# conv0 phase: routing constants moved from the Activation queue to the SP queue among the weight loads, with the matching Vector wait and copy moved

A Trainium2 kernel in raw Bass, reviewed for correctness before it was run.

## The reference

~~~python
import numpy as np
import jax
import jax.numpy as jnp
def _softmax(x, axis=-1):
    return jax.nn.softmax(x, axis=axis)
def _gelu(x):
    return jax.nn.gelu(x, approximate=True)
def _silu(x):
    return jax.nn.silu(x)
def _sigmoid(x):
    return jax.nn.sigmoid(x)
def _layernorm(x, axis=-1, eps=1e-05):
    m = jnp.mean(x, axis=axis, keepdims=True)
    v = jnp.var(x, axis=axis, keepdims=True)
    return (x - m) / jnp.sqrt(v + eps)
def _scatter_add(tgt, idx, src, axis=0):
    return tgt.at[idx].add(src)
def _segment_sum(src, seg, n):
    return jax.ops.segment_sum(src, seg, n)
kernel_name = 'mk_metaformer_d2_conv_nchw512_r4_e0ccdc'
def setup_inputs(seed: int=0):
    np.random.seed(seed)
    _w = jnp.asarray
    def _rec_inputs():
        import jax
        import jax.numpy as jnp
        _gk = jax.random.key(seed)
        x = -0.0001329 + 0.9999 * jax.random.normal(jax.random.fold_in(_gk, 1), (16, 128, 24, 24), jnp.float32)
        return x
    x = _rec_inputs()
    def _L0_conv_setup():
        import jax, jax.numpy as jnp
        import numpy as np
        from jax import lax
        DW_HASH_CH = 1337
        DW_HASH_KH = 7919
        DW_HASH_KW = 2971
        DW_HASH_LAYER = 104729
        SIGN_HASH_A = 4099
        SIGN_HASH_B = 6151
        SIGN_HASH_C = 14887
        CHANNELS = 128
        KH, KW = (7, 7)
        CODEBOOK_SIZE = 1024
        LAYER_ID = 3
        STRIDE = (1, 1)
        PADDING = ((3, 3), (3, 3))
        def _hash_tables():
            ch = np.arange(CHANNELS).reshape(CHANNELS, 1, 1)
            kh = np.arange(KH).reshape(1, KH, 1)
            kw = np.arange(KW).reshape(1, 1, KW)
            idx = (ch * DW_HASH_CH + kh * DW_HASH_KH + kw * DW_HASH_KW + LAYER_ID * DW_HASH_LAYER) % CODEBOOK_SIZE
            bits = (ch * SIGN_HASH_A + kh * SIGN_HASH_B + kw * SIGN_HASH_C + LAYER_ID * (SIGN_HASH_A + 29)) % 2
            signs = bits.astype(np.float32) * 2.0 - 1.0
            return (jnp.asarray(idx), jnp.asarray(signs))
        _IDX, _SIGNS = _hash_tables()
        key = jax.random.key(seed)
        k1, k2 = jax.random.split(key)
        x = jax.random.normal(k1, (16, CHANNELS, 24, 24), dtype=jnp.float32)
        codebook = jax.random.normal(k2, (CODEBOOK_SIZE,), dtype=jnp.float32) * 0.01
        bias = jnp.zeros((CHANNELS,), dtype=jnp.float32)
        return {'x': x, 'codebook': codebook, 'bias': bias}
    _L0_conv_all = _L0_conv_setup()
    _L0_conv_in = {k: v for k, v in _L0_conv_all.items() if k in ('codebook', 'bias')}
    del _L0_conv_all
    def _L0_ffn_setup():
        import jax, jax.numpy as jnp
        import numpy as np
        D_MODEL = 128
        D_FF = 512
        NUM_EXPERTS = 8
        TOP_K = 2
        key = jax.random.key(seed)
        k_x, k_g, k_w1, k_w2 = jax.random.split(key, 4)
        x = jax.random.normal(k_x, (8, 1024, D_MODEL), dtype=jnp.float32)
        Wg = jax.random.normal(k_g, (D_MODEL, NUM_EXPERTS), dtype=jnp.float32) * (1.0 / np.sqrt(D_MODEL))
        W1 = jax.random.normal(k_w1, (NUM_EXPERTS, D_MODEL, D_FF), dtype=jnp.float32) * (1.0 / np.sqrt(D_MODEL))
        W2 = jax.random.normal(k_w2, (NUM_EXPERTS, D_FF, D_MODEL), dtype=jnp.float32) * (1.0 / np.sqrt(D_FF))
        return {'x': x, 'Wg': Wg, 'W1': W1, 'W2': W2}
    _L0_ffn_all = _L0_ffn_setup()
    _L0_ffn_in = {k: v for k, v in _L0_ffn_all.items() if k in ('Wg', 'W1', 'W2')}
    del _L0_ffn_all
    def _L1_conv_setup():
        import jax, jax.numpy as jnp
        from jax import lax
        import numpy as np
        UP = 2
        DOWN = 2
        PADDING = (11, 10, 11, 10)
        GAIN = float(np.sqrt(2.0))
        SLOPE = 0.2
        CLAMP = 256.0
        UP_TAPS = 12
        IN_CUTOFF = 8.0
        OUT_CUTOFF = 8.0
        IN_HALF_WIDTH = 6.0
        OUT_HALF_WIDTH = 6.0
        TEMP_FS = 32.0
        def _design_lowpass(numtaps, cutoff, width, fs):
            nyq = fs / 2.0
            atten = 2.285 * (numtaps - 1) * np.pi * (width / nyq) + 7.95
            if atten > 50.0:
                beta = 0.1102 * (atten - 8.7)
            elif atten > 21.0:
                beta = 0.5842 * (atten - 21.0) ** 0.4 + 0.07886 * (atten - 21.0)
            else:
                beta = 0.0
            m = np.arange(numtaps) - (numtaps - 1) / 2.0
            c = cutoff / nyq
            h = c * np.sinc(c * m)
            h = h * np.kaiser(numtaps, beta)
            h = h / np.sum(h)
            return h.astype(np.float32)
        def _upfirdn2d_sep(x, f, up, down, pad, gain):
            N, C, H, W = x.shape
            fr = f[::-1].astype(x.dtype)
            kH = fr.reshape(1, 1, -1, 1)
            kW = fr.reshape(1, 1, 1, -1)
            px0, px1, py0, py1 = pad
            xr = x.reshape(N * C, 1, H, W)
            xr = lax.conv_general_dilated(xr, kH, window_strides=(down, 1), padding=((py0, py1 + up - 1), (0, 0)), lhs_dilation=(up, 1))
            xr = lax.conv_general_dilated(xr, kW, window_strides=(1, down), padding=((0, 0), (px0, px1 + up - 1)), lhs_dilation=(1, up))
            Ho, Wo = (xr.shape[2], xr.shape[3])
            return xr.reshape(N, C, Ho, Wo) * gain
        key = jax.random.key(seed)
        k1, k2 = jax.random.split(key)
        x = jax.random.normal(k1, (8, 128, 16, 16), dtype=jnp.float32)
        bias = jax.random.normal(k2, (128,), dtype=jnp.float32) * 0.1
        up_filter = jnp.asarray(_design_lowpass(UP_TAPS, IN_CUTOFF, IN_HALF_WIDTH * 2, TEMP_FS))
        down_filter = jnp.asarray(_design_lowpass(UP_TAPS, OUT_CUTOFF, OUT_HALF_WIDTH * 2, TEMP_FS))
        return {'x': x, 'bias': bias, 'up_filter': up_filter, 'down_filter': down_filter}
    _L1_conv_all = _L1_conv_setup()
    _L1_conv_in = {k: v for k, v in _L1_conv_all.items() if k in ('bias', 'up_filter', 'down_filter')}
    del _L1_conv_all
    def _L1_ffn_setup():
        import jax, jax.numpy as jnp
        import numpy as np
        TOP_K = 2
        key = jax.random.key(seed)
        k0, k1, k2, k3, k4 = jax.random.split(key, 5)
        B, S, D, F, E = (1, 512, 128, 256, 8)
        scale = 0.02
        hidden_states = jax.random.normal(k0, (B, S, D), dtype=jnp.float32)
        router_w = jax.random.normal(k1, (D, E), dtype=jnp.float32) * scale
        w1 = jax.random.normal(k2, (E, D, F), dtype=jnp.float32) * scale
        w2 = jax.random.normal(k3, (E, F, D), dtype=jnp.float32) * scale
        w3 = jax.random.normal(k4, (E, D, F), dtype=jnp.float32) * scale
        return {'hidden_states': hidden_states, 'router_w': router_w, 'w1': w1, 'w2': w2, 'w3': w3}
    _L1_ffn_all = _L1_ffn_setup()
    _L1_ffn_in = {k: v for k, v in _L1_ffn_all.items() if k in ('router_w', 'w1', 'w2', 'w3')}
    del _L1_ffn_all
    return {'x': x, 'L0_conv_codebook': _L0_conv_in['codebook'], 'L0_conv_bias': _L0_conv_in['bias'], 'L0_ffn_Wg': _L0_ffn_in['Wg'], 'L0_ffn_W1': _L0_ffn_in['W1'], 'L0_ffn_W2': _L0_ffn_in['W2'], 'L1_conv_bias': _L1_conv_in['bias'], 'L1_conv_up_filter': _L1_conv_in['up_filter'], 'L1_conv_down_filter': _L1_conv_in['down_filter'], 'L1_ffn_router_w': _L1_ffn_in['router_w'], 'L1_ffn_w1': _L1_ffn_in['w1'], 'L1_ffn_w2': _L1_ffn_in['w2'], 'L1_ffn_w3': _L1_ffn_in['w3']}
def reference(x, L0_conv_codebook, L0_conv_bias, L0_ffn_Wg, L0_ffn_W1, L0_ffn_W2, L1_conv_bias, L1_conv_up_filter, L1_conv_down_filter, L1_ffn_router_w, L1_ffn_w1, L1_ffn_w2, L1_ffn_w3):
    import jax
    import jax.numpy as jnp
    def _L0_conv_ref(x, codebook, bias):
        import jax, jax.numpy as jnp
        import numpy as np
        from jax import lax
        DW_HASH_CH = 1337
        DW_HASH_KH = 7919
        DW_HASH_KW = 2971
        DW_HASH_LAYER = 104729
        SIGN_HASH_A = 4099
        SIGN_HASH_B = 6151
        SIGN_HASH_C = 14887
        CHANNELS = 128
        KH, KW = (7, 7)
        CODEBOOK_SIZE = 1024
        LAYER_ID = 3
        STRIDE = (1, 1)
        PADDING = ((3, 3), (3, 3))
        def _hash_tables():
            ch = np.arange(CHANNELS).reshape(CHANNELS, 1, 1)
            kh = np.arange(KH).reshape(1, KH, 1)
            kw = np.arange(KW).reshape(1, 1, KW)
            idx = (ch * DW_HASH_CH + kh * DW_HASH_KH + kw * DW_HASH_KW + LAYER_ID * DW_HASH_LAYER) % CODEBOOK_SIZE
            bits = (ch * SIGN_HASH_A + kh * SIGN_HASH_B + kw * SIGN_HASH_C + LAYER_ID * (SIGN_HASH_A + 29)) % 2
            signs = bits.astype(np.float32) * 2.0 - 1.0
            return (jnp.asarray(idx), jnp.asarray(signs))
        _IDX, _SIGNS = _hash_tables()
        weight = codebook[_IDX] * _SIGNS.astype(codebook.dtype)
        weight = weight[:, None, :, :]
        out = lax.conv_general_dilated(x, weight, window_strides=STRIDE, padding=PADDING, dimension_numbers=('NCHW', 'OIHW', 'NCHW'), feature_group_count=CHANNELS)
        return out + bias[None, :, None, None]
    def _L0_ffn_ref(x, Wg, W1, W2):
        import jax, jax.numpy as jnp
        import numpy as np
        D_MODEL = 128
        D_FF = 512
        NUM_EXPERTS = 8
        TOP_K = 2
        B, S, D = x.shape
        E = Wg.shape[-1]
        router_logits = jnp.einsum('bsd,de->bse', x, Wg)
        top_logits, top_idx = jax.lax.top_k(router_logits, TOP_K)
        top_w = jax.nn.softmax(top_logits, axis=-1)
        combine = jnp.sum(jax.nn.one_hot(top_idx, E, dtype=x.dtype) * top_w[..., None], axis=-2)
        xt = x.reshape(B * S, D)
        cw = combine.reshape(B * S, E)
        out = jnp.zeros_like(xt)
        for e in range(E):
            h = jax.nn.silu(xt @ W1[e]) @ W2[e]
            out = out + cw[:, e:e + 1] * h
        return out.reshape(B, S, D)
    def _L1_conv_ref(x, bias, up_filter, down_filter):
        import jax, jax.numpy as jnp
        from jax import lax
        import numpy as np
        UP = 2
        DOWN = 2
        PADDING = (11, 10, 11, 10)
        GAIN = float(np.sqrt(2.0))
        SLOPE = 0.2
        CLAMP = 256.0
        UP_TAPS = 12
        IN_CUTOFF = 8.0
        OUT_CUTOFF = 8.0
        IN_HALF_WIDTH = 6.0
        OUT_HALF_WIDTH = 6.0
        TEMP_FS = 32.0
        def _design_lowpass(numtaps, cutoff, width, fs):
            nyq = fs / 2.0
            atten = 2.285 * (numtaps - 1) * np.pi * (width / nyq) + 7.95
            if atten > 50.0:
                beta = 0.1102 * (atten - 8.7)
            elif atten > 21.0:
                beta = 0.5842 * (atten - 21.0) ** 0.4 + 0.07886 * (atten - 21.0)
            else:
                beta = 0.0
            m = np.arange(numtaps) - (numtaps - 1) / 2.0
            c = cutoff / nyq
            h = c * np.sinc(c * m)
            h = h * np.kaiser(numtaps, beta)
            h = h / np.sum(h)
            return h.astype(np.float32)
        def _upfirdn2d_sep(x, f, up, down, pad, gain):
            N, C, H, W = x.shape
            fr = f[::-1].astype(x.dtype)
            kH = fr.reshape(1, 1, -1, 1)
            kW = fr.reshape(1, 1, 1, -1)
            px0, px1, py0, py1 = pad
            xr = x.reshape(N * C, 1, H, W)
            xr = lax.conv_general_dilated(xr, kH, window_strides=(down, 1), padding=((py0, py1 + up - 1), (0, 0)), lhs_dilation=(up, 1))
            xr = lax.conv_general_dilated(xr, kW, window_strides=(1, down), padding=((0, 0), (px0, px1 + up - 1)), lhs_dilation=(1, up))
            Ho, Wo = (xr.shape[2], xr.shape[3])
            return xr.reshape(N, C, Ho, Wo) * gain
        y = _upfirdn2d_sep(x, up_filter, UP, 1, PADDING, float(UP * UP))
        y = y + bias[None, :, None, None]
        y = jnp.where(y >= 0, y, y * SLOPE) * GAIN
        y = jnp.clip(y, -CLAMP, CLAMP)
        y = _upfirdn2d_sep(y, down_filter, 1, DOWN, (0, 0, 0, 0), 1.0)
        return y
    def _L1_ffn_ref(hidden_states, router_w, w1, w2, w3):
        import jax, jax.numpy as jnp
        import numpy as np
        TOP_K = 2
        B, S, D = hidden_states.shape
        E = router_w.shape[1]
        x = hidden_states.reshape(-1, D)
        T = x.shape[0]
        router_logits = x @ router_w
        probs = jax.nn.softmax(router_logits.astype(jnp.float32), axis=-1)
        routing_weights, selected_experts = jax.lax.top_k(probs, TOP_K)
        routing_weights = routing_weights / routing_weights.sum(axis=-1, keepdims=True)
        routing_weights = routing_weights.astype(x.dtype)
        combine = jnp.zeros((T, E), dtype=x.dtype).at[jnp.arange(T)[:, None], selected_experts].add(routing_weights)
        gate = jax.nn.silu(jnp.einsum('td,edf->tef', x, w1))
        up = jnp.einsum('td,edf->tef', x, w3)
        h = gate * up * combine[:, :, None]
        out = jnp.einsum('tef,efd->td', h, w2)
        return out.reshape(B, S, D)
    def _gn(v, G=32, eps=1e-05):
        B_, C_, H_, W_ = v.shape
        g = v.reshape(B_, G, C_ // G, H_, W_)
        m = jnp.mean(g, axis=(2, 3, 4), keepdims=True)
        s = jnp.var(g, axis=(2, 3, 4), keepdims=True)
        return ((g - m) / jnp.sqrt(s + eps)).reshape(v.shape)
    def _ln_c(v, eps=1e-06):
        m = jnp.mean(v, axis=1, keepdims=True)
        s = jnp.var(v, axis=1, keepdims=True)
        return (v - m) / jnp.sqrt(s + eps)
    def _ln_t(v, eps=1e-05):
        m = jnp.mean(v, axis=-1, keepdims=True)
        s = jnp.var(v, axis=-1, keepdims=True)
        return (v - m) / jnp.sqrt(s + eps)
    def _to_tokens(v):
        B_, C_, H_, W_ = v.shape
        return v.reshape(B_, C_, H_ * W_).transpose(0, 2, 1)
    def _from_tokens(t, like):
        B_, C_, H_, W_ = like.shape
        return t.transpose(0, 2, 1).reshape(B_, C_, H_, W_)
    x = x + _L0_conv_ref(_ln_c(x), L0_conv_codebook, L0_conv_bias)
    t = _to_tokens(x)
    t = t + _L0_ffn_ref(_ln_t(t), L0_ffn_Wg, L0_ffn_W1, L0_ffn_W2)
    x = _from_tokens(t, x)
    x = x + _L1_conv_ref(_ln_c(x), L1_conv_bias, L1_conv_up_filter, L1_conv_down_filter)
    t = _to_tokens(x)
    t = t + _L1_ffn_ref(_ln_t(t), L1_ffn_router_w, L1_ffn_w1, L1_ffn_w2, L1_ffn_w3)
    x = _from_tokens(t, x)
    return x
_drawn_inputs = setup_inputs
def setup_inputs(seed=0):
    import zlib
    import numpy as np
    out = dict(_drawn_inputs(seed))
    spreads = {'L0_conv_bias': (0.0, 0.1)}
    factors = {'L1_ffn_router_w': 8.0, 'L1_ffn_w1': 8.0, 'L1_ffn_w2': 8.0, 'L1_ffn_w3': 8.0}
    for name, (base, spread) in spreads.items():
        noise = np.random.default_rng([zlib.crc32(name.encode()), seed]).standard_normal(out[name].shape)
        drawn = base * np.exp(spread * noise) if base else spread * noise
        out[name] = jnp.asarray(drawn.astype(out[name].dtype))
    for name, factor in factors.items():
        out[name] = (out[name] * factor).astype(out[name].dtype)
    return out
~~~

## The kernel before

This version passed the check below.

Parts that the change does not touch are left out, as marked.

~~~python
from contextlib import ExitStack, contextmanager
import numpy as np
import concourse.bass as bass
from concourse import mybir
F32 = mybir.dt.float32
F32R = mybir.dt.float32r
BF16 = mybir.dt.bfloat16
I32 = mybir.dt.int32
U32 = mybir.dt.uint32
ALU = mybir.AluOpType
ACT = mybir.ActivationFunctionType
AX = mybir.AxisListType
P = 128
IMAGES, SIDE = 16, 24
PIXELS = SIDE * SIDE
TOKENS = IMAGES * PIXELS
TILES = TOKENS // P
EXPERTS = 8
FF = 512
BLOCKS = 2 * TILES + EXPERTS
TABLE = BLOCKS + 8
REGION = TOKENS + P
SPARE = TABLE - 2 * TILES
PAY = 132
DEST, WEIGHT = P, P + 1
NORM_STEPS, PICK_STEPS, PLACE_STEPS = 3, 5, 4
CGS, CIN = 5, 26
CP = CGS * SIDE
LAST_CIN = P - CIN * (CGS - 1)
LAST_P = (CGS - 1) * SIDE
TAPS, HALO = 7, 3
WPAD = SIDE + 2 * HALO
NW = SIDE * IMAGES
KLEN = TAPS * CP
WRING, NRING = 4, 3
ROWS = 5
TPX = ROWS * SIDE
QT = 5
IG = 4
IMAGE_GROUPS = IMAGES // IG
GROUPS = IMAGE_GROUPS * QT
NC = IG * P
CHOICES = 2 * IG
ANSWERS = GROUPS * TPX * CHOICES
FIR = 12
UP = 58
PAIRS = UP // 2
PPX = 2 * UP
N_UP = 2 * ROWS + 4
N_DOWN = 2 * ROWS
GAIN = float(np.sqrt(2.0))
@contextmanager
def stage_semaphores(nc, prefix):
    taken = []
    def named(name):
        taken.append(nc.alloc_semaphore(name=prefix + name))
# ... lines 57 to 73 left out
def groups(eng, step, between=None):
# ... lines 75 to 78 left out
    with eng.Fori(1, IMAGE_GROUPS) as ig:
        for q in range(QT):
            step(ig, q)
def before(ig, q):
    if q:
        return ig, q - 1
    return None if isinstance(ig, int) and ig == 0 else (ig - 1, QT - 1)
class Chain:
    def __init__(self, eng, sem, base=0):
        self.eng, self.sem, self.base, self.n = eng, sem, base, 0
    def after(self, ins, beat=None):
        ins.then_inc(self.sem, 1)
        self.n += 1
        need(self.eng, self.sem, self.base + self.n, beat)
def conv0_phase(nc, io, r, xs, x):
    with ExitStack() as ctx:
        sb = lambda n, s, d=F32: ctx.enter_context(nc.sbuf_tensor(n, s, d))
        sem = ctx.enter_context(stage_semaphores(nc, ""))
        cen = sb("c0_cen", [P, NW, CIN])
        part, rstd = sb("c0_part", [P, NW]), sb("c0_rstd", [P, NW])
        wring = sb("c0_w", [P, WRING, KLEN])
        wh, wl = sb("c0_wh", [P, 2, KLEN], F32R), sb("c0_wl", [P, 2, KLEN], F32R)
        nrm = sb("c0_nrm", [P, NRING, IMAGE_GROUPS, WPAD, IG])
        ph, pl = sb("c0_ph", [P, 2, IMAGE_GROUPS, WPAD, IG], F32R), sb("c0_pl", [P, 2, IMAGE_GROUPS, WPAD, IG], F32R)
        bias, check, osign = sb("c0_bias", [P, CIN]), sb("c0_check", [P, NW]), sb("c0_osign", [P, 2])
        mean_w, before_f = sb("c0_meanw", [P, CP]), sb("before_f", [P, P])
        sq = r.x[:].rearrange("p g t c -> p (g t c)")[:, 0:NW * CIN].rearrange("p (n c) -> p n c", c=CIN)
        ps_stat = [ctx.enter_context(nc.psum_tensor(f"c0_ps{i}", [P, 512], F32)) for i in range(4)]
        ps = [ctx.enter_context(nc.psum_tensor(f"c0_acc{i}", [P, 512], F32)) for i in range(4)]
        mean_w_in, consts_in, route_consts, blank_in = sem("c0_mean_w_in"), sem("c0_consts_in"), sem("c0_route_consts"), sem("c0_blank_in")
        x_in = [sem(f"c0_x_in{i}") for i in range(4)]
        w_in = [sem(f"c0_w_in{i}") for i in range(WRING)]
        (cleared, ones_set, summed, mean_ready, centred, squared, var_summed, var_ready, var_eps, std_ready, inverted, rstd_ready,
         before_ready) = (sem("c0_" + n) for n in ("cleared", "ones", "summed", "mean", "centred", "squared", "var_summed", "var",
                                                   "var_eps", "std", "inverted", "rstd", "before"))
        wh_ready, w_free, normed, ph_ready, split_ready, acc_ready, scaled, acc_free = (
            sem("c0_" + n) for n in ("wh", "w_free", "normed", "ph", "split", "acc", "scaled", "acc_free"))
        Q = NW // 4
        quarter = lambda q: slice(q * Q, (q + 1) * Q)
        block = ctx.enter_context(nc.Block())
        @block.sync
        def _(sp):
            for q in range(4):
                sp.dma_start(x[0:CP, quarter(q), :], io["xh"][:, quarter(q), :]).then_inc(x_in[q], 16)
            for i in range(CIN):
                if i >= WRING:
                    sp.wait_ge(w_free, i - WRING + 1)
                sp.dma_start(wring[0:CP, i % WRING, :], io["w0"][i]).then_inc(w_in[i % WRING], 16)
            sp.wait_ge(route_consts, 16 * 9)
            sp.wait_ge(blank_in, 16)
        @block.gpsimd
        def _(pool):
            nc.gpsimd.memset(sq[LAST_P:CP, :, LAST_CIN:CIN], 0.0).then_inc(cleared, 1)
            pool.wait_ge(cleared, 1)
            nc.gpsimd.memset(nrm[:, :, :, 0:HALO, :].rearrange("p s g w t -> p (s g) w t"), 0.0).then_inc(cleared, 1)
            nc.gpsimd.memset(nrm[:, :, :, HALO + SIDE:, :].rearrange("p s g w t -> p (s g) w t"), 0.0).then_inc(cleared, 1)
            nc.gpsimd.memset(r.ones[:], 1.0).then_inc(ones_set, 1)
            pool.wait_ge(cleared, 3)
            pool.wait_ge(ones_set, 1)
            pool.wait_ge(rstd_ready, 1)
            for i in range(CIN):
                if i >= NRING:
                    pool.wait_ge(split_ready, i - NRING + 1)
                nc.gpsimd.tensor_tensor(nrm[0:CP, i % NRING, :, HALO:HALO + SIDE, :].rearrange("p g w t -> p g (w t)"),
                                        cen[0:CP, :, i].rearrange("p (g n) -> p g n", g=IMAGE_GROUPS),
                                        rstd[0:CP, :].rearrange("p (g n) -> p g n", g=IMAGE_GROUPS), ALU.mult).then_inc(normed, 1)
        @block.scalar
        def _(act):
            act.dma_start(mean_w[0:CP], io["mean_w"]).then_inc(mean_w_in, 16)
            for dst, name in ((bias[0:CP], "bias0"), (check[0:CP], "check"), (osign[0:CP], "osign")):
                act.dma_start(dst, io[name]).then_inc(consts_in, 16)
            for dst, name in ((r.ident[:], "ident"), (before_f[:], "before"), (r.region[:], "region"),
                              (r.wg[:, 0, :], "wg0"), (r.wg[:, 1, :], "wg1"), (r.block_no[:], "block_no"), (r.dest[:], "dest")):
                act.dma_start(dst, io[name]).then_inc(route_consts, 16)
            act.dma_start(r.iota8[:].rearrange("p a e -> p (a e)"), io["iota8"]).then_inc(route_consts, 16)
            act.dma_start(r.blank[:].rearrange("p e c -> p (e c)"), io["blank"]).then_inc(route_consts, 16)
            act.dma_start(xs[EXPERTS * REGION:, :], io["blank_rows"]).then_inc(blank_in, 16)
            def square(q):
                act.wait_ge(centred, q + 1)
                nc.scalar.activation(sq[0:CP, quarter(q), 0:LAST_CIN], cen[0:CP, quarter(q), 0:LAST_CIN], ACT.Square)
                nc.scalar.activation(sq[0:LAST_P, quarter(q), LAST_CIN:CIN], cen[0:LAST_P, quarter(q), LAST_CIN:CIN], ACT.Square
                                     ).then_inc(squared, 1)
            def high_w(i):
                act.wait_ge(w_in[i % WRING], 16 * (i // WRING + 1))
                if i >= 2:
                    act.wait_ge(acc_ready, i - 1)
                nc.scalar.activation(wh[0:CP, i % 2], wring[0:CP, i % WRING], ACT.Copy).then_inc(wh_ready, 1)
            def high_x(i):
                act.wait_ge(normed, i + 1)
                nc.scalar.activation(ph[0:CP, i % 2], nrm[0:CP, i % NRING], ACT.Copy).then_inc(ph_ready, 1)
            def scale_out(i):
                act.wait_ge(acc_ready, i + 1)
                acc = ps[i % 4][0:CP, 0:NW].rearrange("p (a b t) -> p a b t", b=2, t=IG)
                for odd in range(2):
                    ins = nc.scalar.activation(acc[:, :, odd, :], acc[:, :, odd, :], ACT.Identity, bias=bias[0:CP, i:i + 1],
                                               scale=osign[0:CP, (i + odd) % 2:(i + odd) % 2 + 1])
                ins.then_inc(scaled, 1)
            for q in range(4):
                square(q)
            act.wait_ge(var_eps, 1)
            nc.scalar.activation(rstd[0:CP], rstd[0:CP], ACT.Sqrt).then_inc(std_ready, 1)
            for i in range(2):
                high_w(i)
            act.wait_ge(cleared, 3)
            high_x(0)
            act.wait_ge(consts_in, 48)
            for i in range(CIN):
                if i + 1 < CIN:
                    if i + 1 >= 2:
                        high_w(i + 1)
                    high_x(i + 1)
                if i:
                    scale_out(i - 1)
            scale_out(CIN - 1)
        @block.tensor
        def _(pe):
            pe.wait_ge(mean_w_in, 16)
            def mean(q):
                pe.wait_ge(summed, q + 1)
# ... lines 198 to 221 left out
        def _(dve):
            def add_up(q):
                dve.wait_ge(x_in[q], 16)
                nc.vector.tensor_reduce(part[0:CP, quarter(q)], x[0:CP, quarter(q), :], AX.X, ALU.add).then_inc(summed, 1)
            def centre(q):
                dve.wait_ge(mean_ready, q + 1)
                nc.vector.tensor_tensor(cen[0:CP, quarter(q), :], x[0:CP, quarter(q), :],
                                        ps_stat[q][0:CP, 0:Q].unsqueeze(2).to_broadcast([CP, Q, CIN]), ALU.subtract
                                        ).then_inc(centred, 1)
            def sum_squares(q):
                if q == 0:
                    dve.wait_ge(cleared, 1)
                dve.wait_ge(squared, q + 1)
                nc.vector.tensor_reduce(part[0:CP, quarter(q)], sq[0:CP, quarter(q), :], AX.X, ALU.add).then_inc(var_summed, 1)
            def add_eps(q):
                dve.wait_ge(var_ready, q + 1)
                return nc.vector.tensor_scalar(rstd[0:CP, quarter(q)], ps_stat[q][0:CP, Q:2 * Q], 1e-6, None, ALU.add)
            def low_w(i):
                dve.wait_ge(wh_ready, i + 1)
                nc.vector.tensor_tensor(wl[0:CP, i % 2], wring[0:CP, i % WRING], wh[0:CP, i % 2].bitcast(F32), ALU.subtract
                                        ).then_inc(w_free, 1)
            def low_x(i):
                dve.wait_ge(ph_ready, i + 1)
                nc.vector.tensor_tensor(pl[0:CP, i % 2], nrm[0:CP, i % NRING], ph[0:CP, i % 2].bitcast(F32), ALU.subtract
                                        ).then_inc(split_ready, 1)
            def add_out(i):
                dve.wait_ge(scaled, i + 1)
                nc.vector.tensor_tensor(x[0:CP, :, i], ps[i % 4][0:CP, 0:NW], x[0:CP, :, i], ALU.add).then_inc(acc_free, 1)
            add_up(0)
            add_up(1)
            centre(0)
            add_up(2)
            centre(1)
            sum_squares(0)
            add_up(3)
            centre(2)
            sum_squares(1)
            centre(3)
            sum_squares(2)
            add_eps(0)
            add_eps(1)
            sum_squares(3)
            add_eps(2)
            add_eps(3).then_inc(var_eps, 1)
            dve.wait_ge(route_consts, 16 * 9)
            nc.vector.tensor_copy(r.before[:], before_f[:]).then_inc(before_ready, 1)
            dve.wait_ge(consts_in, 48)
            dve.wait_ge(std_ready, 1)
            nc.vector.reciprocal(rstd[0:CP], rstd[0:CP]).then_inc(inverted, 1)
            dve.wait_ge(inverted, 1)
            nc.vector.tensor_tensor(rstd[0:CP], rstd[0:CP], check[0:CP], ALU.mult).then_inc(rstd_ready, 1)
            low_w(0)
            low_w(1)
            low_x(0)
            for i in range(CIN):
                if i + 1 < CIN:
                    if i + 1 >= 2:
                        low_w(i + 1)
                    low_x(i + 1)
                if i:
                    add_out(i - 1)
            add_out(CIN - 1)
            dve.wait_ge(acc_free, CIN)
            dve.wait_ge(before_ready, 1)
class Routing:
    def __init__(self, nc, ctx):
        sb = lambda n, s, d=F32: ctx.enter_context(nc.sbuf_tensor(n, s, d))
        self.x = sb("x", [P, GROUPS, IG, P])
        self.ident = sb("ident", [P, P])
        self.before = sb("before", [P, P], BF16)
        self.ones = sb("ones", [P, P], BF16)
        self.blank = sb("blank", [P, EXPERTS, PAY])
        self.iota8 = sb("iota8", [P, CHOICES, EXPERTS])
        self.region = sb("region", [P, IG * EXPERTS])
        self.block_no = sb("block_no", [1, TABLE])
        self.dest = sb("dest", [P, GROUPS, CHOICES], I32)
        self.wg = sb("wg", [P, 2, EXPERTS])
        self.table = sb("table", [1, 2, TABLE], I32)
        self.gh = sb("gh", [P, N_UP * PPX], F32R)
        self.gl = sb("gl", [P, N_UP * PPX], F32R)
        self.down = sb("down", [P, N_DOWN * TPX])
class ExpertWeights:
    def __init__(self, nc, ctx, layer):
        sb = lambda n, d=F32: ctx.enter_context(nc.sbuf_tensor(f"{n}_{layer}", [P, EXPERTS * FF], d))
        self.w1h, self.w1l, self.w2 = sb("w1h", F32R), sb("w1l", F32R), sb("w2")
        self.w1f = self.w1l[:].bitcast(F32)
def weights_load(wt, eng, io, layer, w_in):
    k2 = FF // P if layer == 0 else FF // P // 2
    eng.dma_start(wt.w1f, io[f"w1_{layer}"].rearrange("p e f -> p (e f)")).then_inc(w_in, 16)
    eng.dma_start(wt.w2[:].rearrange("p (e k) -> p e k", e=EXPERTS)[:, :, 0:k2 * P],
                  io[f"w2_{layer}"].rearrange("p e c d -> p e (c d)")).then_inc(w_in, 16)
class Norm:
    def __init__(self, nc, ctx, sem, name, eps):
        sb = lambda n, s: ctx.enter_context(nc.sbuf_tensor(f"{name}_{n}", s, F32))
        self.nc, self.eps = nc, eps
        self.stats, self.mv = sb("stats", [P, IG, 6]), sb("mv", [P, IG, 2])
        self.rstd, self.shift = sb("rstd", [P, IG]), sb("shift", [P, IG])
        self.chain, self.beat = sem(f"{name}_chain"), sem(f"{name}_beat")
        self.var_ready, self.std_ready, self.shifted, self.act_beat, self.applied = (sem(f"{name}_{n}") for n in ("var", "std", "shift", "act_beat", "applied"))
def norm_measure(m, dve, ig, q, x):
    nc, px, g = m.nc, pixels(q), QT * ig + q
    ch = Chain(dve, m.chain, NORM_STEPS * g)
    for t in range(IG):
        ins = nc.vector.bn_stats(m.stats[0:px, t, :], x[:, t, :])
# ... lines 326 to 356 left out
class Router:
    def __init__(self, nc, ctx, sem, r, layer, xs, one_table=True):
        sb = lambda n, s, d=F32: ctx.enter_context(nc.sbuf_tensor(f"r{layer}_{n}", s, d))
        ps = lambda n: ctx.enter_context(nc.psum_tensor(f"r{layer}_ps_{n}", [P, 512], F32))
        self.nc, self.r, self.layer, self.xs = nc, r, layer, xs
        self.norm = Norm(nc, ctx, sem, f"ln{layer}", 1e-5)
        self.xn = sb("xn", [P, QT, 2, IG, PAY])
# ... lines 364 to 386 left out
def route_dest(ro, dve, ig, q):
# ... lines 388 to 391 left out
    ro.nc.vector.tensor_copy(
        ro.xn[0:px, q, :, :, DEST].bitcast(I32),
        ro.r.dest[0:px, bass.ds(QT * ig + q, 1), :].rearrange("p a (t k) -> p k (a t)", k=2))
def route_normalise(ro, dve, ig, q):
    px = pixels(q)
# ... lines 397 to 410 left out
def route_turn(ro, pe, ig, q):
# ... lines 412 to 414 left out
    for t in range(IG):
        ins = ro.nc.tensor.transpose(ro.ps_t[:, t * P:t * P + px], ro.xn[0:px, q, 0, t, 0:P], ro.r.ident[0:px, 0:px])
    ins.then_inc(ro.turned, 1)
def route_copy_turned(ro, act, ig, q):
# ... lines 419 to 423 left out
def route_logits(ro, pe, ig, q):
# ... lines 425 to 427 left out
    for t in range(IG):
        ins = ro.nc.tensor.matmul(ro.ps_l[0:px, t * EXPERTS:(t + 1) * EXPERTS], ro.xnt[:, t, 0:px],
                                    ro.r.wg[:, ro.layer, :], start=True, stop=True)
    ins.then_inc(ro.logits_ready, 1)
def route_pick(ro, dve, ig, q):
# ... lines 433 to 442 left out
    ch.after(ins)
    ch.after(nc.vector.tensor_tensor(ro.onehot[0:px], ro.r.iota8[0:px].rearrange("p (t k) e -> p t k e", k=2),
                                     ro.top_at[0:px, :, 0:2].unsqueeze(3).to_broadcast([px, IG, 2, EXPERTS]), ALU.is_equal))
    ch.after(nc.vector.tensor_tensor(ro.picked[0:px], ro.onehot[0:px, :, 0, :], ro.onehot[0:px, :, 1, :], ALU.add))
# ... lines 447 to 453 left out
def route_ranks(ro, pe, ig, q, tb=None):
# ... lines 455 to 459 left out
    out = lambda t: ro.ps_rank[0:px, t * EXPERTS:IG * EXPERTS]
    nc.tensor.matmul(out(0), ro.r.before[0:px, 0:px], ro.picked[0:px].rearrange("p t e -> p (t e)"), start=True, stop=False)
    for t in range(IG - 1):
        nc.tensor.matmul(out(t + 1), ro.r.ones[0:px, 0:px],
# ... lines 464 to 466 left out
def route_place(ro, dve, ig, q):
# ... lines 468 to 473 left out
    nc.vector.tensor_tensor(ro.earlier[0:px], ro.earlier[0:px], ro.group_sum[0:px], ALU.add)
    ch.after(nc.vector.tensor_tensor(ro.rank[0:px], ro.ps_rank[0:px, 0:IG * EXPERTS], ro.r.region[0:px], ALU.add))
    nc.vector.reciprocal(ro.xn[0:px, q, 0, :, WEIGHT], ro.den[0:px])
    rank = ro.rank[0:px].rearrange("p (t e) -> p t e", e=EXPERTS).unsqueeze(2).to_broadcast([px, IG, 2, EXPERTS])
# ... lines 478 to 483 left out
def route_scatter(ro, pool, ig, q):
# ... lines 485 to 487 left out
    for t in range(IG):
        for k in range(2):
            c = 2 * t + k
            ro.nc.gpsimd.indirect_dma_start(ro.xs, bass.IndirectOffsetOnAxis(ap=ro.slot[0:px, q, c:c + 1], axis=0),
                                              ro.xn[0:px, q, k, t, :], None).then_inc(ro.scattered[q], 16)
def route_count_all(ro, pe):
# ... lines 494 to 496 left out
def route_make_table(ro, dve):
# ... lines 498 to 500 left out
    ch.after(nc.vector.tensor_copy(ro.count[:], ro.ps_rank[:, 0:EXPERTS]))
    nc.vector.tensor_tensor(ro.tail_i[:], ro.count[0:1], r.region[0:1, 0:EXPERTS], ALU.add).then_inc(ro.tail_ready, 1)
    ch.after(nc.vector.tensor_scalar(ro.nblk_i[:], ro.count[:], float(P - 1), None, ALU.add))
    ch.after(nc.vector.tensor_scalar(ro.nblk_i[:], ro.nblk_i[:], 7, None, ALU.arith_shift_right))
# ... lines 505 to 508 left out
    wide = lambda v: v[0:1, :].unsqueeze(1).to_broadcast([1, TABLE, EXPERTS])
    block_no = r.block_no[:].unsqueeze(2).to_broadcast([1, TABLE, EXPERTS])
    ch.after(nc.vector.tensor_tensor(ro.passed[:], block_no, wide(ro.upto), ALU.is_ge))
    t_e, t_prev, t_j, t_f = ro.t_e, ro.t_prev, ro.t_j, ro.t_f
    ch.after(nc.vector.tensor_reduce(t_e[:], ro.passed[:], AX.X, ALU.add))
    ch.after(nc.vector.tensor_tensor(ro.passed[:], ro.passed[:], wide(ro.nblk), ALU.mult))
    ch.after(nc.vector.tensor_reduce(t_prev[:], ro.passed[:], AX.X, ALU.add))
    ch.after(nc.vector.tensor_tensor(t_j[:], r.block_no[:], t_prev[:], ALU.subtract))
    ch.after(nc.vector.tensor_scalar(t_j[:], t_j[:], float(P), None, ALU.mult))
    ch.after(nc.vector.scalar_tensor_tensor(t_f[:], t_e[:], float(REGION), t_j[:], ALU.mult, ALU.add))
    nc.vector.tensor_copy(r.table[:, 0, :], t_f[:])
    ch.after(nc.vector.tensor_scalar(t_e[:], t_e[:], float(EXPERTS - 1), None, ALU.min))
# ... lines 521 to 527 left out
FIRST_REST = (IMAGE_GROUPS - 2, 1)
class Tables:
    PART = 64
    REST = TABLE - PART
    PACKED = PART - (EXPERTS - 1)
    TABLE_END = TABLE - PACKED
    def __init__(self, nc, ctx, sem, ro, r, room):
        sb = lambda n, s, d=F32: ctx.enter_context(nc.sbuf_tensor(f"tables_{n}", s, d))
# ... lines 536 to 550 left out
def tables_prepare(tb, dve):
    no = tb.r.block_no[:, 0:EXPERTS]
    tb.nc.vector.tensor_tensor(tb.below[:], no.unsqueeze(2).to_broadcast([1, EXPERTS, EXPERTS]),
                               no.unsqueeze(1).to_broadcast([1, EXPERTS, EXPERTS]), ALU.is_ge).then_inc(tb.chain, 1)
# ... lines 555 to 560 left out
def tables_passed(tb, dve, ch, scratch, size, at):
    wide, expert, _, _, past_e = scratch
    ch.after(tb.nc.vector.tensor_tensor(wide[:, 0:size], tb.r.block_no[:, 0:size].unsqueeze(2).to_broadcast([1, size, EXPERTS]),
                                        tb.upto[:].unsqueeze(1).to_broadcast([1, size, EXPERTS]), ALU.is_ge))
    ch.after(tb.nc.vector.tensor_reduce(past_e[:, 0:size], wide[:, 0:size], AX.X, ALU.add))
    ch.after(tb.nc.vector.tensor_scalar(expert[:, at:at + size], past_e[:, 0:size], float(EXPERTS - 1), None, ALU.min))
def tables_rows(tb, dve, ch, scratch, size, first, n, begin, ready):
    nc, (wide, _, _, past, past_e) = tb.nc, scratch
    ch.after(nc.vector.tensor_tensor(wide[:, 0:size], wide[:, 0:size], n.unsqueeze(1).to_broadcast([1, size, EXPERTS]), ALU.mult))
    ch.after(nc.vector.tensor_reduce(past[:, 0:size], wide[:, 0:size], AX.X, ALU.add))
    ch.after(nc.vector.scalar_tensor_tensor(past[:, 0:size], past[:, 0:size], -1.0, tb.r.block_no[:, 0:size], ALU.mult, ALU.add))
    if begin is not None:
        ch.after(nc.vector.tensor_scalar(past[:, 0:size], past[:, 0:size], begin, None, ALU.add))
    ch.after(nc.vector.scalar_tensor_tensor(past[:, 0:size], past_e[:, 0:size], float(REGION // P), past[:, 0:size],
                                            ALU.mult, ALU.add))
    nc.vector.tensor_scalar(tb.r.table[:, 0, first:first + size], past[:, 0:size], float(P), None, ALU.mult).then_inc(ready, 1)
# ... lines 577 to 585 left out
def tables_part(tb, dve, step):
    nc, ro, ch = tb.nc, tb.ro, tables_chain(tb, dve)
    if step == 0:
# ... lines 589 to 591 left out
        ch.after(nc.vector.tensor_copy(tb.n[:], tb.n_i[:]))
    elif step == 1:
        tables_sums(tb, dve, ch)
    elif step == 2:
        tables_passed(tb, dve, ch, tb.part, tb.PART, 0)
    elif step == 3:
        tables_rows(tb, dve, ch, tb.part, tb.PART, 0, tb.n[:], None, tb.part_ready)
    elif step == 4:
        tables_pack(tb, dve, ch, tb.part, tb.PART, 0, tb.part_ready)
    elif step == 5:
        ch.after(nc.vector.tensor_scalar(tb.upto[:], tb.upto[:], float(tb.PART), None, ALU.min))
        ch.after(nc.vector.tensor_copy(tb.done[:, 0:1], tb.upto[:, 0:1]))
        ch.after(nc.vector.tensor_tensor(tb.done[:, 1:EXPERTS], tb.upto[:, 1:EXPERTS], tb.upto[:, 0:EXPERTS - 1], ALU.subtract))
    tb.steps = ch.base + ch.n
def tables_rest(tb, dve, step):
    nc, ro, r, ch = tb.nc, tb.ro, tb.r, tables_chain(tb, dve)
    if step == 0:
        need(dve, ro.counted, 1)
        ch.after(nc.vector.tensor_copy(ro.count[0:1], ro.ps_rank[0:1, 0:EXPERTS]))
        nc.vector.tensor_tensor(ro.tail_i[:], ro.count[0:1], r.region[0:1, 0:EXPERTS], ALU.add).then_inc(ro.tail_ready, 1)
        ch.after(nc.vector.tensor_scalar(tb.n_i[:], ro.count[0:1], float(P - 1), None, ALU.add))
        ch.after(nc.vector.tensor_scalar(tb.n_i[:], tb.n_i[:], 7, None, ALU.arith_shift_right))
    elif step == 1:
        ch.after(nc.vector.tensor_copy(tb.upto[:], tb.n_i[:]))
        ch.after(nc.vector.tensor_tensor(tb.n[:], tb.upto[:], tb.done[:, 0:EXPERTS], ALU.subtract))
        ch.after(nc.vector.tensor_tensor(ro.count[0:1], tb.upto[:], tb.done[:, 1:EXPERTS + 1], ALU.subtract))
        tables_sums(tb, dve, ch)
    elif step == 2:
        ch.after(nc.vector.tensor_copy(tb.rest[1][:, 0:EXPERTS - 1], tb.part[1][:, tb.PACKED:tb.PART]))
        tables_passed(tb, dve, ch, tb.rest, tb.REST, EXPERTS - 1)
    elif step == 3:
        tables_rows(tb, dve, ch, tb.rest, tb.REST, tb.PART, ro.count[0:1], tb.done[:, 0:1], tb.rest_ready)
    elif step == 4:
        tables_pack(tb, dve, ch, tb.rest, tb.TABLE_END, tb.PACKED, tb.rest_ready)
    tb.steps = ch.base + ch.n
def route_store_tail(ro, sp, e):
    if e == 0:
        sp.wait_ge(ro.tail_ready, 1)
    end = sp.value_load(ro.tail_i[0:1, e:e + 1], min_val=0, max_val=EXPERTS * REGION - P)
    sp.dma_start(ro.xs[bass.ds(end, P), :], ro.r.blank[:, e, :]).then_inc(ro.tails, 16)
def route_finish(ro, pool):
    for q in range(QT):
        pool.wait_ge(ro.scattered[q], 16 * CHOICES * IMAGE_GROUPS)
def route0_phase(nc, io, r, wt, xs, c0_x, x1d):
    with ExitStack() as ctx:
        sem = ctx.enter_context(stage_semaphores(nc, "r0_"))
        ro = Router(nc, ctx, sem, r, 0, xs)
        fa, fb = (ctx.enter_context(nc.sbuf_tensor(n, [P, N_UP * PPX], F32)) for n in ("factor_a", "factor_b"))
        down_b = ctx.enter_context(nc.sbuf_tensor("down_b", [P, N_DOWN * TPX], F32))
# ... lines 641 to 647 left out
        LAST = (IMAGE_GROUPS - 1, QT - 1)
        @block.sync
        def _(sp):
# ... lines 651 to 661 left out
            def load_weights():
                for dst, name in ((fa, "up_a"), (fb, "up_b"), (r.down, "down_a"), (down_b, "down_b")):
                    sp.dma_start(dst[:], io[name].rearrange("p m k -> p (m k)")).then_inc(factors_in, 16)
                weights_load(wt, sp, io, 0, w_in)
            for q in range(QT):
# ... lines 667 to 675 left out
        def _(act):
# ... lines 677 to 679 left out
            def step(ig, q):
                last = before(ig, q)
                norm_root(ro.norm, act, ig, q)
                if last:
# ... lines 684 to 698 left out
        def _(pe):
            def step(ig, q):
                last = before(ig, q)
                if last:
                    route_ranks(ro, pe, *last)
# ... lines 704 to 709 left out
        def _(dve):
            def step(ig, q):
                last = before(ig, q)
                need(dve, x_in[q], 16 * CGS * (ig + 1), ro.norm.beat)
                norm_measure(ro.norm, dve, ig, q, r.x[0:pixels(q), bass.ds(QT * ig + q, 1)].rearrange("p a t c -> p (a t) c"))
# ... lines 715 to 731 left out
class Experts:
    U, AHEAD = 8, 7
    STEPS = BLOCKS // U
    def __init__(self, nc, sem, r, wt, layer, xs, ys, sbuf, psum, turn_b=None):
        self.nc, self.r, self.wt, self.layer, self.xs, self.ys, self.turn_b = nc, r, wt, layer, xs, ys, turn_b
        self.chunks = FF // P if layer == 0 else FF // P // 2
        self.hid = self.chunks * P
        self.xg, self.dest, self.weight, self.xh, self.xl, self.gate, self.h, self.ht, self.y = sbuf
        self.ps_x, self.ps_h, self.ps_ht, self.ps_y = psum
        self.x_in = [sem(f"x_in{s}") for s in range(self.U)]
# ... lines 742 to 763 left out
def experts_load(ex, sp, second_part=None, besides=None):
    U, AHEAD = ex.U, ex.AHEAD
    row = lambda b: sp.value_load(ex.r.table[0:1, 0, bass.ds(b, 1)], min_val=0, max_val=EXPERTS * REGION + (SPARE - 1) * P)
    def load(b, slot, again):
        start = row(b)
        if again:
            sp.wait_ge(ex.x_split, b - U + 1)
        sp.dma_start(ex.xg[:, slot, :], ex.xs[bass.ds(start, P), :]).then_inc(ex.x_in[slot], 16)
    for s in range(AHEAD):
        load(s, s, False)
# ... lines 774 to 781 left out
def experts_scatter(ex, pool):
    U = ex.U
    def step(it, s, first):
        pool.wait_ge(ex.y_ready, U * it + s + 1)
        pool.sem_inc(ex.pool_beat, 1)
        ex.nc.gpsimd.indirect_dma_start(ex.ys, bass.IndirectOffsetOnAxis(ap=ex.dest[:, s:s + 1], axis=0),
                                        ex.y[:, s, :], None).then_inc(ex.stored[s], 16)
    ex.steps(pool, step)
    for s in range(U):
        pool.wait_ge(ex.stored[s], 16 * ex.STEPS)
def experts_multiply(ex, pe, second_part=None, room=None, before_steps=None):
# ... lines 793 to 799 left out
    def turn_x(b, s, turn_no, early):
# ... lines 801 to 803 left out
        if not early:
            pe.wait_ge(x_split, b - 1)
        nc.tensor.transpose(ex.ps_x[s % 2][:, 0:P], ex.xg[:, s % U, 0:P], r.ident[:]).then_inc(x_turned, 1)
    def first_product(b, s, w, early):
        if early and room is not None:
# ... lines 809 to 817 left out
    def turn_h(b, s, early):
# ... lines 819 to 823 left out
        for c in range(chunks):
            ins = nc.tensor.transpose(ex.ps_ht[s % 2][:, c * P:(c + 1) * P], ex.h[:, s % 2, c * P:(c + 1) * P], r.ident[:])
        ins.then_inc(h_turned, 1)
    def second_product(b, s, w, early):
# ... lines 828 to 898 left out
def experts_split(ex, dve, besides=None):
    nc, U, layer, hid = ex.nc, ex.U, ex.layer, ex.hid
    def split(b, s, turn_no, early):
# ... lines 902 to 905 left out
        if not isinstance(turn_no, int) or turn_no:
            dve.wait_ge(ex.stored[slot], 16 * turn_no)
        nc.vector.tensor_copy(ex.dest[:, slot:slot + 1], ex.xg[:, slot, DEST:DEST + 1].bitcast(I32))
        nc.vector.tensor_copy(ex.weight[:, slot:slot + 1], ex.xg[:, slot, WEIGHT:WEIGHT + 1])
        nc.vector.tensor_copy(ex.xh[:, i, :], ex.ps_x[i][:, 0:P]).then_inc(ex.hi_done, 1)
# ... lines 911 to 939 left out
def expert0_phase(nc, r, wt, xs, ys):
    with ExitStack() as ctx:
        sb = lambda n, s, d=F32: ctx.enter_context(nc.sbuf_tensor(f"e0_{n}", s, d))
        sem = ctx.enter_context(stage_semaphores(nc, "e0_"))
        ps = lambda n: [ctx.enter_context(nc.psum_tensor(f"e0_ps_{n}{i}", [P, 512], F32)) for i in range(2)]
        U = Experts.U
        sbuf = (sb("xg", [P, U, PAY]), sb("dest", [P, U], I32), sb("weight", [P, U]), sb("xh", [P, 2, P], F32R),
                sb("xl", [P, 2, P], F32R), None, sb("h", [P, 2, FF]), sb("ht", [P, 2, FF]), sb("y", [P, U, P]))
        ex = Experts(nc, sem, r, wt, 0, xs, ys, sbuf, (ps("x"), ps("h"), ps("ht"), ps("y")))
        block = ctx.enter_context(nc.Block())
        @block.sync
# ... lines 951 to 964 left out
class Answers:
    def __init__(self, nc, ctx, sem, r, ys, ring):
        self.nc, self.r, self.ring = nc, r, ring
        self.places = ys[0:ANSWERS].rearrange("(g p n) c -> p g (n c)", p=TPX, n=CHOICES)
        self.y = ctx.enter_context(nc.sbuf_tensor(f"answers_{ring}", [P, ring, IG, 2, P], F32))
# ... lines 970 to 976 left out
def answers_add(an, eng, vector, ig, q):
    px, s, g = pixels(q), q % an.ring, QT * ig + q
    per_turn = len(range(s, QT, an.ring))
    x = an.r.x[0:px, bass.ds(g, 1)].rearrange("p a t c -> p (a t) c")
    need(eng, an.y_in[s], 16 * (per_turn * ig + q // an.ring + 1), an.beat)
# ... lines 982 to 984 left out
def conv1_expert1_phase(nc, io, r, wt, xs, ys):
    with ExitStack() as ctx:
        sb = lambda n, s, d=F32: ctx.enter_context(nc.sbuf_tensor(f"c1_{n}", s, d))
# ... lines 988 to 990 left out
        R, ARING = 10, 3
        BATCHES = (PAIRS + 1) // 2
# ... lines 993 to 995 left out
        a, c = sb("a", [P, ARING, 2, NC]), sb("c", [P, R, NC])
        ro = Router(nc, ctx, sem, r, 1, xs, one_table=False)
        tb = Tables(nc, ctx, sem, ro, r, a[0:1].rearrange("p b t n -> p (b t n)"))
        ps_y = [ctx.enter_context(nc.psum_tensor(f"c1_py{i}", [P, 512], F32)) for i in range(2)]
        ps_z = [ctx.enter_context(nc.psum_tensor(f"c1_pz{i}", [P, 512], F32)) for i in range(3)]
# ... lines 1001 to 1004 left out
        AHEAD = 7
        LAG = 8
        up_w = lambda m: slice(m * PPX, (m + 1) * PPX)
        last_pair = lambda q: min(ROWS * q + 2 * ROWS - 1, PAIRS - 1)
        MEASURE, ROOT, SCALE, HIGH, SPLIT = ([ROWS * q - n for q in range(QT)] for n in (8, 6, 5, 4, 3))
        DOWN = [last_pair(q) + LAG for q in range(QT)]
        after = lambda n: [s + n for s in DOWN]
        U = Experts.U
# ... lines 1013 to 1018 left out
        sbuf = (part(U * PAY).rearrange("p (u c) -> p u c", u=U), part(U).bitcast(I32), part(U),
                xh[:, 0, 0:2 * P].rearrange("p (i c) -> p i c", i=2), xl[:, 0, 0:2 * P].rearrange("p (i c) -> p i c", i=2),
                part(2 * hid).rearrange("p (i c) -> p i c", i=2), part(2 * hid).rearrange("p (i c) -> p i c", i=2),
                part(2 * hid).rearrange("p (i c) -> p i c", i=2), part(U * P).rearrange("p (u c) -> p u c", u=U))
        ex = Experts(nc, sem, r, wt, 1, xs, ys, sbuf, ([ps_z[2], ro.ps_t], ps_y, ps_z[0:2], [ro.ps_l, ro.ps_rank]),
                     turn_b=Tables.PART // U - 1)
        ALL = IMAGE_GROUPS
# ... lines 1026 to 1090 left out
        def _(pe):
# ... lines 1092 to 1095 left out
            def up(ig, p):
# ... lines 1097 to 1105 left out
                for j, (m, k, q) in enumerate(parts):
                    ins = three(ps_y[p % 2][0:PPX, :], up_w(m), k, xh[0:k, q, :], xl[0:k, q, :], j == 0, j == len(parts) - 1)
                ins.then_inc(y_raw, 1)
            def down(ig, p):
# ... lines 1110 to 1133 left out
            def room(what, s):
                if what == "x" and s == 0 or what == "ht":
                    pe.wait_ge(z_added, QT * ALL)
                elif what == "x":
                    pe.wait_ge(ro.xnt_ready, QT * ALL)
                elif what == "h":
                    pe.wait_ge(y_copied, PAIRS * ALL)
                    pe.wait_ge(w_low, EXPERTS)
                elif s % 2 == 0:
                    pe.wait_ge(ro.picked_ready, QT * ALL)
                else:
# ... lines 1145 to 1196 left out
        def _(dve):
# ... lines 1198 to 1211 left out
            def leaky(ig, b):
                i, clamp, ps = BATCHES * ig + b, 256.0 / GAIN, batch_of(b)
                need(dve, y_copied, PAIRS * ig + ps[-1] + 1)
                need(dve, down_done, PAIRS * ig + max(last_user(p, R, PAIRS) for p in ps) + 1)
                out = c[0:PPX, ps[0] % R:ps[0] % R + len(ps), :]
                raw = a[0:PPX, b % ARING, 0:len(ps), :]
                nc.vector.scalar_tensor_tensor(out, raw, 0.2, raw, ALU.mult, ALU.max).then_inc(y_leaky, 1)
# ... lines 1219 to 1349 left out
def metaformer(nc, io, out):
    dram = lambda n, rows, cols: nc.dram_tensor(n, (rows, cols), F32).ap()
    x1 = nc.dram_tensor("x1", (IMAGE_GROUPS, CGS, SIDE, SIDE, IG, CIN), F32).ap()
    xs, ys = dram("routed", EXPERTS * REGION + SPARE * P, PAY), dram("answers", ANSWERS + (EXPERTS + SPARE) * P, P)
    with ExitStack() as ctx:
        r = Routing(nc, ctx)
        with ExitStack() as inner:
            x = inner.enter_context(nc.sbuf_tensor("c0_x", [P, NW, CIN], F32))
# ... lines 1358 to 1365 left out
def kernel(**inputs):
# ... lines 1367 to 1370 left out
    io = {k[3:]: nc.dram_tensor(k, v.shape, mybir.dt.from_np(v.dtype), kind="ExternalInput").ap() for k, v in arrays.items()}
    out = nc.dram_tensor("out", (TOKENS, P), F32, kind="ExternalOutput").ap()
# ... lines 1373 to 1376 left out
~~~

## The change

The nine routing constants and the blank rows of `xs` are not needed while the first convolution starts up, so they should not compete with the loads of `x`, `mean_w` and the first weights. The change issues them from SP, one after each weight load from the ninth on, so that they trickle in behind the ring. Vector's wait for them, and its bf16 copy of `before`, move from ahead of the normalisation to the end of the channel loop, where the data has long arrived. ACT is left with only four small loads.

~~~diff
--- before.py
+++ after.py
@@ -117,14 +117,25 @@
         quarter = lambda q: slice(q * Q, (q + 1) * Q)
         block = ctx.enter_context(nc.Block())
         @block.sync
         def _(sp):
+            later = ((r.ident[:], "ident"), (before_f[:], "before"), (r.region[:], "region"), (r.wg[:, 0, :], "wg0"),
+                     (r.wg[:, 1, :], "wg1"), (r.block_no[:], "block_no"), (r.dest[:], "dest"),
+                     (r.iota8[:].rearrange("p a e -> p (a e)"), "iota8"), (r.blank[:].rearrange("p e c -> p (e c)"), "blank"))
+            def later_constant(n):
+                if n < len(later):
+                    dst, name = later[n]
+                    sp.dma_start(dst, io[name]).then_inc(route_consts, 16)
+                elif n == len(later):
+                    sp.dma_start(xs[EXPERTS * REGION:, :], io["blank_rows"]).then_inc(blank_in, 16)
             for q in range(4):
                 sp.dma_start(x[0:CP, quarter(q), :], io["xh"][:, quarter(q), :]).then_inc(x_in[q], 16)
             for i in range(CIN):
                 if i >= WRING:
                     sp.wait_ge(w_free, i - WRING + 1)
                 sp.dma_start(wring[0:CP, i % WRING, :], io["w0"][i]).then_inc(w_in[i % WRING], 16)
+                if i >= 2 * WRING:
+                    later_constant(i - 2 * WRING)
             sp.wait_ge(route_consts, 16 * 9)
             sp.wait_ge(blank_in, 16)
         @block.gpsimd
         def _(pool):
@@ -146,14 +157,8 @@
         def _(act):
             act.dma_start(mean_w[0:CP], io["mean_w"]).then_inc(mean_w_in, 16)
             for dst, name in ((bias[0:CP], "bias0"), (check[0:CP], "check"), (osign[0:CP], "osign")):
                 act.dma_start(dst, io[name]).then_inc(consts_in, 16)
-            for dst, name in ((r.ident[:], "ident"), (before_f[:], "before"), (r.region[:], "region"),
-                              (r.wg[:, 0, :], "wg0"), (r.wg[:, 1, :], "wg1"), (r.block_no[:], "block_no"), (r.dest[:], "dest")):
-                act.dma_start(dst, io[name]).then_inc(route_consts, 16)
-            act.dma_start(r.iota8[:].rearrange("p a e -> p (a e)"), io["iota8"]).then_inc(route_consts, 16)
-            act.dma_start(r.blank[:].rearrange("p e c -> p (e c)"), io["blank"]).then_inc(route_consts, 16)
-            act.dma_start(xs[EXPERTS * REGION:, :], io["blank_rows"]).then_inc(blank_in, 16)
             def square(q):
                 act.wait_ge(centred, q + 1)
                 nc.scalar.activation(sq[0:CP, quarter(q), 0:LAST_CIN], cen[0:CP, quarter(q), 0:LAST_CIN], ACT.Square)
                 nc.scalar.activation(sq[0:LAST_P, quarter(q), LAST_CIN:CIN], cen[0:LAST_P, quarter(q), LAST_CIN:CIN], ACT.Square
@@ -262,10 +267,8 @@
             add_eps(1)
             sum_squares(3)
             add_eps(2)
             add_eps(3).then_inc(var_eps, 1)
-            dve.wait_ge(route_consts, 16 * 9)
-            nc.vector.tensor_copy(r.before[:], before_f[:]).then_inc(before_ready, 1)
             dve.wait_ge(consts_in, 48)
             dve.wait_ge(std_ready, 1)
             nc.vector.reciprocal(rstd[0:CP], rstd[0:CP]).then_inc(inverted, 1)
             dve.wait_ge(inverted, 1)
@@ -279,8 +282,10 @@
                         low_w(i + 1)
                     low_x(i + 1)
                 if i:
                     add_out(i - 1)
+            dve.wait_ge(route_consts, 16 * 9)
+            nc.vector.tensor_copy(r.before[:], before_f[:]).then_inc(before_ready, 1)
             add_out(CIN - 1)
             dve.wait_ge(acc_free, CIN)
             dve.wait_ge(before_ready, 1)
 class Routing:
~~~

## The check

The check is the build for the chip, then a run in the instruction-level simulator with its race detector on. The run must end, and the outputs must be finite and agree with the reference within bounds. The ways it can end:

A. it passes
B. a data race: two accesses to the same memory (SBUF, PSUM or DRAM) that nothing orders, a PSUM bank conflict among them
C. a semaphore race: a wait that different increments can meet, or an increment or clear that is not ordered with a wait and can change what the wait sees
D. deadlock or hang: instructions wait on each other for ever, whether the build finds the cycle, the simulator stops, or the run times out
E. NaN or inf turns up in an output or on the way
F. wrong values: finite, but they differ from the reference by more than the check allows
G. a read of memory that was never written or still holds another tile's data, or an access out of bounds
H. the build refuses the kernel: no space, an operand or instruction that the hardware rules do not allow, or a check of the builder such as low-precision accumulation
I. the chip stops the program with an error

## The review, before the run

**Deadlock, the first risk.** SP now issues constants only after waits on Vector's progress, and Vector waits for those constants.
- SP's gate at trip i is `sp.wait_ge(w_free, i - WRING + 1)`. The constants go out for `i >= 2 * WRING`, so n = i - 8.
- The last needed item, n = 9 (`blank_rows`), goes out at i = 17, which needs `w_free` >= 14. The ninth constant goes out at i = 16, which needs 13.
- `w_free` is raised by `low_w`. Vector issues `low_w(0)` and `low_w(1)` before the loop and `low_w(i + 1)` inside it, so all 26 precede the new place of `dve.wait_ge(route_consts, 16 * 9)`.
- Had the wait stayed before `low_w(0)`, SP would have stopped at i = 4 with no constant issued. The wait moved together with the loads, so no cycle remains.

**Other engines behind that wait.** Only the copy of `before_f`, `add_out(25)` and the closing waits follow it on Vector.
- `add_out(25)` gives the 26th `acc_free`. Four accumulators in `ps[i % 4]` mean the last product needs only about 22 of them, and `add_out(24)` is already issued.
- ACT's `scale_out(25)` needs `acc_ready`, not `acc_free`. `low_x(25)` is issued at trip 24, so Pool and PE are not held either.

**Counts.** `later` has nine entries, giving 9 x 16 = 144 on `route_consts`. Both waiters, SP and Vector, ask for the full 144, so no partial mixture of completions can satisfy them. `blank_in` gets one 16 and is waited for at 16. For n = 10 to 17 `later_constant` does nothing. `CIN` = 26 reaches n = 17, so every item is issued exactly once. `consts_in` stays at 48 from three ACT loads, and `mean_w_in` at 16.

**Orderings lost by moving Vector's wait.** Between the old and new places Vector reads `check`, `rstd`, `wring`, `wh`, `nrm`, `ph`, PSUM and `x`. None is a routing constant. `check` has its own `dve.wait_ge(consts_in, 48)`, and `rstd` has `std_ready` and `inverted`. The old wait guarded only `before_f`, and the copy still sits directly behind it.

**Buffers.** Destinations are `r.ident`, `before_f`, `r.region`, both halves of `r.wg`, `r.block_no`, `r.dest`, `r.iota8`, `r.blank` and the tail of `xs`. The alias in this phase is `sq` over `r.x`, which none of them touches. `r.ones`, set by Pool, and `r.before`, written by Vector, are not DMA targets. No shown conv0 compute instruction reads a destination except the copy of `before_f`.

**End of phase.** SP still waits for 144 and for `blank_in`. Vector still waits for `before_ready` after `acc_free` reaches 26. So the later reads of the constants, and the reuse of `before_f`'s space, stay ordered by the block's end.

**Weight ring.** `w_in[i % WRING]` is still one semaphore per slot, and a slot is refilled only after `low_w` has read it. ACT's read by `high_w` comes before `low_w` through `wh_ready`. The interleaved DMAs use other semaphores, so completion order on the queue does not matter.

**Build rules and numerics.** Sources, destinations and dtypes are as before. The Trainium skill's page "DMA: Bandwidth & Descriptors" puts SP and ACT on the same kind of hardware descriptor path, so a plain copy legal on one is legal on the other. `blank_rows` is 2048 rows of 528 bytes, far under that page's per-engine descriptor limit. The two vector copies and adds around the moved lines start at partition 0. Arithmetic is unchanged.

**Least trusted place.** The PE body of conv0 is partly left out. A wait there on `route_consts` or `before_ready` would now form a cycle. The shown use is `mean_w` and the split weights, and nothing in this phase's products calls for `ident` or `before`, so this is unlikely.

Chances: A 95%, B 1%, C 1%, D 1.5%, E 0.3%, F 0.4%, G 0.4%, H 0.3%, I 0.1%.

Forecast: A.

## The result

The version passed the check. It also gave the right result on a Trainium2 chip.

## Which parts matter

Each of these was run through the same check:

- the change without its part at lines 150 to 155 (from `for dst, name in ((r.ident[:], "ident"), (before_f[:], "before"), (r.r`) of the kernel before: failed with a data race ("RaceCondition: Single-core race (core 0) / WRITE(ident) without proper synchronization with prior op WRITE(ident) that updates c0_route_consts to 16, but this WRITE only waited on c0_route_consts >= 0. Both are SDMA packets (numbered per (queue, engine) ring, over the whole run, in the order their producers registered them): prior is packets on HWDGE queue of Activation (qActDynamicHW) engines 0,1,2,3,4,5,6,7,8,9,10,11,12,13,14,15 (#4 on engine 0); current is packets on HWDGE queue of SP (qSPDynamicHW) engines 0,1,2,3,4,5,6,7,8,9,10,11,12,13,14,15 (#13 o")
- the change without its part at lines 266 to 267 (from `dve.wait_ge(route_consts, 16 * 9)`) of the kernel before: deadlocked ("DeadlockException: Deadlock detected! / simulate(): machine quiescent with 54 timeline(s) still parked — deadlock: /   core 0 I-1052: parked on SemWait { wait: SyncWait { sync_type: semaphore, id: 102, ant_name: Some("c0_route_consts"), wait_mode: sem_ge_imm, wait_value: Some(144), wait_reg: None }, receive_overhead_ns: 7 }")

## Why

The change moves ten DMAs from ACT to SP and puts them behind a ring that Vector drains. Two things had to move with them: the old ACT issues, and Vector's early wait. The partial runs confirm both.

**The wait on Vector.** On SP the first constant goes out at trip i = 8 of the weight loop and the ninth at i = 16, because of `later_constant(i - 2 * WRING)` with `WRING` = 4. Before them SP passes `sp.wait_ge(w_free, i - WRING + 1)`, which asks for 1 at i = 4 and for 13 at i = 16. In the code shown, only `low_w` raises `w_free`.

In the new Vector code `low_w(0)`, `low_w(1)` and every `low_w(i + 1)` stand ahead of `dve.wait_ge(route_consts, 16 * 9)`. All 26 increments are therefore issued before Vector can stop there. `low_x(25)` is issued at trip 24, so Vector has issued its part of the splitting as well. Only the copy of `before_f`, `add_out(25)` and the closing waits follow.

The run that kept the early wait shows the other case. In Vector's order that wait stands before the reciprocal, so before `rstd_ready` and before `low_w(0)`. In SP's order the wait for `w_free` >= 1 stands at i = 4, before any constant. Vector holds what SP needs, and SP holds what Vector needs. The run stopped with "parked on SemWait" on `c0_route_consts` for 144. The message does not name the engine. By code order it is Vector, since SP cannot have reached its own closing wait for 144.

**The old issues on ACT.** Each destination must have one writer, because nothing orders ACT's constant loads against SP's. The run that left the ACT loads in place was refused with "RaceCondition" on two writes of `ident`, one from each queue. The second write had "only waited on c0_route_consts >= 0".

By counting, such a version would also have raised `route_consts` by 18 x 16 = 288. A wait for 144 could then be met by a mixture of the two sets. The tool stopped on the memory race first, so that point was not reported.

**The count.** With the ACT issues gone, `later` has nine entries, so `route_consts` ends at 144. SP and Vector both wait for that whole total. `blank_in` gets its single 16 at n = 9, trip i = 17, inside `CIN` = 26. A shorter channel loop, fewer than 18 trips, would leave a load out and its wait unmet (not run).

**The copy of `before_f`.** `nc.vector.tensor_copy(r.before[:], before_f[:])` still comes directly behind the wait for 144, so it reads landed data. `r.before` is next read by `route_ranks` in a later phase. The closing `dve.wait_ge(before_ready, 1)` completes the copy before Vector leaves conv0, and so before `before_f` is released. Dropping that closing wait was not run.

**What Vector no longer waits for early.** The work now ahead of the wait reads `check`, `rstd`, the weights, the split inputs, PSUM and `x`. `check` is covered by `dve.wait_ge(consts_in, 48)`, whose three loads stay on ACT. The routing constants are not operands there.

**Not settled.** No timing is shown, so whether the early loads became faster is open. The runs do not show how late Vector's wait has to be. By counting, it must follow `low_w(12)`, issued at trip 11, because the ninth constant needs `w_free` >= 13. A placement between that and the end was not run.

## On a chip

The simulator's pass alone leaves real DMA timing open, but this version also gave the right result on a Trainium2 chip. Whether the move saves time is not shown; the Trainium skill's page "DMA: Bandwidth & Descriptors" says that loads issued from SP and ACT run on the same 16 DMA engines and interleave.

## The review in hindsight

The forecast was right. The deciding step was the comparison of SP's gate with Vector's order: `low_w` precedes "the new place of `dve.wait_ge(route_consts, 16 * 9)`", so all 26 `w_free` increments can be issued first. It also predicted the failure of the half-made change: "Had the wait stayed before `low_w(0)`, SP would have stopped at i = 4 with no constant issued." The run that kept that wait deadlocked on `c0_route_consts`, as that sentence implies.

The review counted each constant once but did not say what would happen if the ACT issues stayed; the other run shows a race on `ident`.

One sentence is too broad. It says that a PE wait on `route_consts` or `before_ready` "would now form a cycle". Only a wait ahead of PE work that the awaited increments themselves depend on would do so; one at the end of PE's program would not.

## What to carry to other kernels

When loads are moved behind a ring's flow control, find every wait on their semaphore and check that nothing behind it on its engine is needed, directly or through another engine, for the ring releases those loads depend on. Here the early wait deadlocked and the late one passed. Delete the old issues in the same change: with both in place the race detector reported two unordered writes to one destination.
